# A change to a kernel

A Trainium2 kernel in raw Bass for eight cores. Each change is traced through the code before it is run; then its result is given, and at the end why.

## The inputs

From the reference program:

~~~python
kernel_name = 'mk_seq_preln_d1_jaxref_2048_915ad6'
~~~

The reference program's inputs, by name, type and shape, before any split over the cores:

~~~text
L0_attn_hidden_states: float32 [4, 2048, 2048]
L0_attn_qkv_w: float32 [6144, 2048]
L0_attn_out_w: float32 [2048, 2048]
L0_attn_gate_w: float32 [2048, 2048]
L0_attn_norm_w: float32 [2048]
L0_ffn_Wr: float32 [2048, 7]
L0_ffn_br: float32 [7]
L0_ffn_gate_bias: float32 [7]
L0_ffn_Wup: float32 [7, 2048, 2048]
L0_ffn_bup: float32 [7, 2048]
L0_ffn_Wgate: float32 [7, 2048, 2048]
L0_ffn_bgate: float32 [7, 2048]
L0_ffn_Wdown: float32 [7, 2048, 2048]
L0_ffn_bdown: float32 [7, 2048]
L0_ffn_Wsu: float32 [2048, 2048]
L0_ffn_bsu: float32 [2048]
L0_ffn_Wsg: float32 [2048, 2048]
L0_ffn_bsg: float32 [2048]
L0_ffn_Wsd: float32 [2048, 2048]
L0_ffn_bsd: float32 [2048]
~~~

## The kernel

This version passes the check below. Parts that the changes do not touch are left out, as marked.

~~~python
import contextlib
import itertools
import numpy as np
import concourse.bass as bass
import concourse.mybir as mybir
from concourse.bass_utils import run_bass_kernel_spmd
F32 = mybir.dt.float32
BF16 = mybir.dt.bfloat16
I32 = mybir.dt.int32
AF = mybir.ActivationFunctionType
ALU = mybir.AluOpType
H, D, BS, HID, NE = 32, 64, 256, 2048, 7
T = 1024
EPS = 1e-5
_nc_cache = [None]
def _host_consts():
    base = 1.0 / 2.0 ** (8.0 / H)
    rate = base ** (np.arange(H, dtype=np.float64) + 1.0)
    factor = 1.0 - 0.0 / (H - 1 + 1e-05) + 1e-05
    slope = rate * factor
    r1 = np.arange(1, BS + 1, dtype=np.float64)
# ... lines 22 to 24 left out
    qdF = np.zeros((4, 128, 4 * BS), np.float32)
    for hp in range(16):
        for p_ in range(128):
            qdF[hp // 4, p_, (hp % 4) * BS:(hp % 4 + 1) * BS] = qd[2 * hp + p_ // 64]
    t_ = np.arange(T, dtype=np.float64)
    kdP = np.exp(-slope[None, :] * (T - 1 - t_[:, None])).reshape(8, 128, H).transpose(1, 0, 2)
    kdO = np.tile(kd.T.reshape(2, 128, H), (4, 1, 1)).transpose(1, 0, 2)
    dist = np.arange(BS)[None, :] - np.arange(BS)[:, None]
    ddT = np.zeros((4, 128, 8, 384), np.float64)
# ... lines 34 to 37 left out
    bdv = np.zeros((128, 16), np.float32)
    for ghp in range(16):
        bdv[0:64, ghp] = bd[2 * ghp]
        bdv[64:128, ghp] = bd[2 * ghp + 1]
# ... lines 42 to 58 stand in the diff
        return _nc_cache[0]
    import ml_dtypes
    qdF_h, kdP_h, kdO_h, ddT_h, bdv_h = _host_consts()
    nc = bass.Bass("TRN2", target_bir_lowering=False, dynamic_dma_scratch_size=8192)
    def din(name, shape):
        return nc.dram_tensor("i_" + name, shape, F32, kind="ExternalInput").ap()
# ... lines 65 to 73 left out
    wup_h = din("wup", [NE, 16, 128, 2048])
    wgt_h = din("wgt", [NE, 16, 128, 2048])
    wdn_h = din("wdn", [NE, 4, 4, 128, 2048])
# ... lines 77 to 86 left out
    br_h = din("br", [128, 56])
    gb_h = din("gb", [128, 56])
    y_h = nc.dram_tensor("y", [T, HID], F32, kind="ExternalOutput").ap()
    ident_f_h = nc.inline_tensor(np.eye(128, dtype=np.float32), "identf_inl").ap()
    ident_b_h = nc.inline_tensor(np.eye(128, dtype=ml_dtypes.bfloat16), "identb_inl").ap()
    onesb_h = nc.inline_tensor(np.ones((128, 1), dtype=ml_dtypes.bfloat16), "onesb_inl").ap()
    _bsel = np.zeros((33, 128), dtype=ml_dtypes.bfloat16)
    _bsel[0, :] = 1.0
    _bsel[32, :] = 1.0
# ... lines 96 to 105 stand in the diff
    kdO_hh = nc.inline_tensor(kdO_h, "kdO_inl").ap()
    ddT_hh = nc.inline_tensor(ddT_h.astype(ml_dtypes.bfloat16), "ddT_inl").ap()
    bdv_hh = nc.inline_tensor(bdv_h, "bdv_inl").ap()
    stack = contextlib.ExitStack()
    def sb(name, shp, dt):
        return stack.enter_context(nc.sbuf_tensor(name, shp, dt))
    def psum(name, shp, dt=F32):
        return stack.enter_context(nc.psum_tensor(name, shp, dt))
    def sem(name):
        return stack.enter_context(nc.semaphore(name))
    ident_f = sb("ident_f", [128, 128], F32)
# ... lines 117 to 120 left out
    bgtP = sb("bgtP", [128, 112], F32)
    bsuP = sb("bsuP", [128, 16], F32)
# ... lines 123 to 133 stand in the diff
    R1 = sb("R1", [128, 16384], BF16)
    R2 = sb("R2", [128, 16384], BF16)
# ... lines 136 to 139 left out
    PC = psum("PC", [128, 512])
# ... lines 141 to 145 left out
    PSUM = {"PA": PA, "PC": PC, "PD": PD, "PE": PE_, "PT": PT,
            "PA0": PA[:, 0:512], "PA1": PA[:, 512:1024], "U0": PD[:, 0:512], "U1": PD[:, 512:1024],
            "U2": PE_[:, 0:512], "U3": PE_[:, 512:1024]}
    SAME = {"PA": ("PA0", "PA1"), "PA0": ("PA",), "PA1": ("PA",), "PD": ("U0", "U1"), "PE": ("U2", "U3"),
# ... lines 150 to 171 left out
    xg = xn + [sb(f"xg{i}", [128, 2048], BF16) for i in range(2, 4)]
    ssd = sb("ssd", [128, 8], F32)
    rms8 = sb("rms8", [128, 8], F32)
    rt = sb("rt", [128, 56 * 10], F32)
    sel = sb("sel", [128, 56], BF16)
    rv = sb("rv", [128, 96], F32)
# ... lines 178 to 185 stand in the diff
    probsTb = sb("probsTb", [7, 1024], BF16)
    with contextlib.ExitStack() as resid:
# ... lines 188 to 190 left out
    with contextlib.ExitStack() as experts:
        R4 = experts.enter_context(nc.sbuf_tensor("R4", [128, 16384], BF16))
    with contextlib.ExitStack() as final:
        yb = [final.enter_context(nc.sbuf_tensor(f"yb{i}", [128, 512], F32)) for i in range(4)]
# ... lines 195 to 200 stand in the diff
    kp = [group[0][0], group[0][2]]
    vp = [group[0][1], group[0][3]]
# ... lines 203 to 209 left out
    full = {b: sem("full_" + b) for b in PSUM}
    freed = {b: sem("freed_" + b) for b in PSUM}
    const_in = sem("const_in")
    x_in = [sem(f"x_in{i}") for i in range(4)]
    slot_in = [sem(f"slot_in{i}") for i in range(len(SLOT))]
# ... lines 215 to 230 stand in the diff
    fin_in = [sem(f"fin_in{i}") for i in range(4)]
    yb_step = sem("yb_step")
# ... lines 233 to 244 left out
    v_rt = sem("v_rt")
# ... lines 246 to 252 left out
    lno_sd = sem("lno_sd")
    lno_step = sem("lno_step")
# ... lines 255 to 261 stand in the diff
    slabs = []
    for n in range(4):
# ... lines 264 to 272 left out
    slabs += [(key, src, j % 10 if j % 10 < 2 else j % 10 + 8) for j, (key, src) in enumerate(own)]
    slabs += [(("gate", m), wg_h[m], (m + 2) % 6) for m in range(16)]
# ... lines 275 to 291 stand in the diff
    slab_src = {}
    prior = {}
# ... lines 294 to 300 left out
        in_slot[i] = key
# ... lines 302 to 308 stand in the diff
    OB = ["U0", "U1", "U2", "U3"]
# ... lines 310 to 321 left out
    def wait_full(eng, key):
        bank, n = use[key]
        eng.wait_ge(full[bank], n)
        return PSUM[bank]
    def wait_freed(eng, key):
        bank, n = use[key]
        eng.wait_ge(freed[bank], n)
    def tensor_program(t):
        rot = [0]
        seen = {}
        def begin(bank, key):
            for other in (bank,) + SAME[bank]:
                if nth[other] > seen.get(other, 0):
                    t.wait_ge(freed[other], nth[other])
                    seen[other] = nth[other]
            nth[bank] += 1
            use[key] = (bank, nth[bank])
            return PSUM[bank]
# ... lines 340 to 343 left out
        def project(key, slab, rhs, ready=None, shapes=None):
# ... lines 345 to 347 left out
            P = begin(bank, key)
            for kc in range(16):
                if ready is not None:
                    ready(kc)
                for hh in range(2):
                    dst = P[:, hh * 512:(hh + 1) * 512]
# ... lines 354 to 359 left out
            m.then_inc(full[bank], 1)
            slab_last[slab] = key
        def token_rows(key, bank, stat, slab4, ready=None, shape=None, bias=None):
            P = begin(bank, key)
# ... lines 364 to 374 left out
            m.then_inc(full[bank], 1)
            for q in range(4):
                slab_last[slab4(q)] = key
        def token_pair(e, n, pair, banks, ready=None):
            P = [begin(bank, ("dn", e, n, i)) for i, bank in zip(pair, banks)]
# ... lines 380 to 387 left out
            for k in range(2):
                m[k].then_inc(full[banks[k]], 1)
            for q in range(4):
                slab_last["dn", e, n, q] = ("dn", e, n, pair[1])
        def transposes(key, src, cols, ident, bank="PT"):
            P = begin(bank, key)
            P = PCb if bank == "PC" else P
            for j, c0 in enumerate(cols):
                m = t.transpose(P[:, j * 128:(j + 1) * 128], src[:, c0:c0 + 128], ident[:, :])
            m.then_inc(full[bank], 1)
        def half_chunk(key, bank, slab, hh):
            w = slab_ready(slab)
            P = begin(bank, key)
# ... lines 401 to 404 left out
            m.then_inc(full[bank], 1)
# ... lines 406 to 417 left out
        def prefix_states(n):
# ... lines 419 to 427 left out
            m.then_inc(full["PC"], 1)
# ... lines 429 to 442 left out
        def scores(n, i):
# ... lines 444 to 459 left out
            m.then_inc(full["PA"], 1)
        def mix(n, i):
# ... lines 462 to 472 left out
            for hs in range(2):
# ... lines 474 to 480 left out
                m = t.matmul(PC[b0:b0 + 64, 0:256], S_bf[b0:b0 + 64, (n * 4 + c) * 64:(n * 4 + c + 1) * 64],
                             qqd[b0:b0 + 64, c * 1024 + blk * 256:c * 1024 + (blk + 1) * 256],
                             start=False, stop=True, tile_position=(64, 64) if hs == 1 else None,
                             skip_group_check=True)
# ... lines 485 to 489 left out
            m.then_inc(full["PC"], 1)
# ... lines 491 to 496 left out
        def sum_squares(mc):
# ... lines 498 to 503 left out
            m.then_inc(full["PT"] if mc == 15 else sq_used, 1)
        unit = 0
        for n in range(4):
            for u in range(24):
# ... lines 508 to 515 left out
                if n == 0 and u == 1:
                    t.wait_ge(const_in, CONSTS)
# ... lines 518 to 538 left out
        def logits(tc):
            for h2 in range(2):
                wait_freed(t, ("xnT", tc, h2))
            if tc == 0:
                t.wait_ge(wr_in, 16)
                begin("PC", "logits")
# ... lines 545 to 547 left out
            if tc == 7:
                m.then_inc(full["PC"], 1)
# ... lines 550 to 563 left out
        def gather_T(e, i):
# ... lines 565 to 567 left out
            transposes(("xgT", e, i), xg[b], [((i % 2) * 8 + j) * 128 for j in range(8)], ident_b,
                       "PC" if e == 0 and i % 2 == 1 else "PT")
        for mc in range(ALONE):
            if mc == 2:
                t.wait_ge(v_rt, 13)
                begin("PC", "rank")
                t.matmul(PC[:, 0:56], tri[:, :], sel[:, :], start=True, stop=False, skip_group_check=True)
                for d in range(1, 8):
                    t.matmul(PC[:, d * 7:56], ones[:, :], sel[:, 0:(8 - d) * 7], start=False, stop=(d == 7),
                             skip_group_check=True)
# ... lines 578 to 600 stand in the diff
        shapes = [t.shape_register(i) for i in range(10)]
# ... lines 602 to 609 left out
        def u_ready(kc):
            wait_freed(t, ("up", e, kc))
        def g_ready(kc):
# ... lines 613 to 620 stand in the diff
                    project(("gt", NE, k - 16), ("gt", NE, k - 16), R2, su_ready if k == 16 else None)
        DB = ["PA0", "PA1", "PC"]
        PAIR_BANKS = [("PA0", "PA1"), ("U0", "U1"), ("U2", "U3")]
        turn_db = 0
        for e in range(NE):
            X, U = (R3, R4) if e % 2 == 0 else (R4, R3)
            load_counts(e)
            for i in range(16):
# ... lines 629 to 645 stand in the diff
                t.wait_ge(bsd_done, 4)
                wait_freed(t, ("prT", 0))
                wait_freed(t, ("prT", 1))
            t.matmul(P[:, 0:512], bsel[0:33, :], bsd2[0:33, n * 512:(n + 1) * 512], start=False, stop=False)
            return t.matmul(P[:, 0:512], probsTb[0:7, tc * 128:(tc + 1) * 128],
                            bdnS[:, n * 512:(n + 1) * 512], start=False, stop=True)
        t.wait_ge(sg_done, 16)
        for n in range(4):
            for tc in range(8):
                token_rows(("dn", NE, n, tc), DB[turn_db % 3],
                           lambda kc: R1[:, kc * 1024 + tc * 128:kc * 1024 + (tc + 1) * 128],
                           lambda q: ("dn", NE, n, q), None, None, lambda P: down_bias(P, n, tc))
                turn_db += 1
    def vector_program(v):
        X = mybir.AxisListType.X
# ... lines 661 to 667 left out
        def ln_T_copy(i, h2):
            wait_full(v, ("lnT", i, h2))
            v.tensor_copy(eight(R2 if i < 8 else R1, h2, i % 8), chunks8(PT[:, :])).then_inc(freed["PT"], 1)
        v.memset(epsc[:, 0:1], EPS).then_inc(eps_set, 1)
        for i in range(8):
# ... lines 673 to 679 left out
            v.wait_ge(lnp_step, 4 * i + 3)
# ... lines 681 to 688 stand in the diff
            v.bn_aggr(agg, per512).then_inc(lno_stat, 1)
        def own_pair(p):
# ... lines 691 to 694 left out
            v.scalar_tensor_tensor(nbl[:, i:i + 2], mvl[:, 2 * i:2 * i + 4].rearrange("p (a b) -> p a b", b=2)[:, :, 0],
                                   -1.0, rl[:, i:i + 2], ALU.mult, ALU.mult).then_inc(lno_step, 1)
        def keep_state(n):
# ... lines 698 to 701 left out
            m.then_inc(freed["PC"], 1)
# ... lines 703 to 707 left out
        for u in range(64):
            kind, n, tc = prefix_unit(u)
            if kind == "kp":
                wait_freed(v, (kind, n, tc))
                piece = kp[n % 2][:, tc * 512:(tc + 1) * 512].rearrange("p (h d) -> p h d", d=64)
                v.tensor_tensor(piece, piece, kdP[:, tc * 32 + n * 8:tc * 32 + n * 8 + 8].unsqueeze(2)
                                .broadcast_to([128, 8, 64]), ALU.mult).then_inc(kkd_done, 1)
# ... lines 715 to 722 left out
        def decay_queries(n, c):
# ... lines 724 to 729 left out
            v.tensor_tensor(qqd[:, c * 1024:(c + 1) * 1024].rearrange("p (b t) -> p b t", t=256),
                            q_fm[:, c * 1024:(c + 1) * 1024].rearrange("p (b t) -> p b t", t=256),
                            qdF[:, c * 256:(c + 1) * 256].unsqueeze(1).broadcast_to([128, 4, 256]),
                            ALU.mult).then_inc(qqd_done, 1)
        def mask(n, i):
# ... lines 735 to 740 left out
            v.tensor_tensor(awT[i % 2][:, :].rearrange("p (a b) -> p a b", b=384),
                            PA[:, :].rearrange("p (a b) -> p a b", b=512)[:, :, 0:384],
                            ddT[:, c * 768:(c + 1) * 768].rearrange("p (a b) -> p a b", b=384),
                            ALU.mult).then_inc(freed["PA"], 1)
        def update_state(n, i):
            ch = n * 4 + i % 4
            v.wait_ge(io_read, 12 * n + i + 1)
            for b0 in (0, 64):
                S64 = S_sb[b0:b0 + 64, ch * 64:(ch + 1) * 64]
                m = v.scalar_tensor_tensor(S64, S64, bdv[b0:b0 + 64, ch:ch + 1],
                                           PC[b0:b0 + 64, 256 + b0:320 + b0], ALU.mult, ALU.add)
            m.then_inc(freed["PC"], 1)
# ... lines 753 to 765 left out
        for n in range(4):
            for u in range(24):
                if n == 0 and u == 1:
                    keep_state(3)
                if u in (10, 12, 14, 16):
                    mc = (u - 10) // 2
                    wait_full(v, ("kT", n, mc))
                    if n == 0 and mc == 0:
                        v.wait_ge(const_in, CONSTS)
                    v.tensor_tensor(
# ... lines 776 to 779 left out
                        .unsqueeze(3).broadcast_to([128, 8, 2, 64]), ALU.mult).then_inc(freed["PT"], 1)
                if n >= 1:
                    attend(n - 1, u)
        for u in range(32):
            if u % 2 == 1:
# ... lines 785 to 789 left out
                v.scalar_tensor_tensor(R3c, R3c, nwP[:, mc:mc + 1], sig[mc % 2], ALU.mult, ALU.mult
# ... lines 791 to 794 left out
        def chunk_T(key, dst, h2, t0):
# ... lines 796 to 801 stand in the diff
        for n in range(4):
            for tc in range(8):
                piece = x2[:, tc * 2048 + n * 512:tc * 2048 + (n + 1) * 512]
                P = wait_full(v, ("out", n, tc))
                v.scalar_tensor_tensor(piece, P[:, 0:512], rms8[:, tc:tc + 1], piece, ALU.mult, ALU.add
                                       ).then_inc(freed[use["out", n, tc][0]], 1)
# ... lines 808 to 810 left out
                if n == 3:
# ... lines 812 to 820 left out
                    v.scalar_tensor_tensor(mv[:, tc * 4 + 3:tc * 4 + 4], m0, -1.0, r0,
                                           ALU.mult, ALU.mult).then_inc(st2, 1)
# ... lines 823 to 825 left out
        def tile56(i):
# ... lines 827 to 836 stand in the diff
        v.tensor_tensor(BG, G, gbB[:, :], ALU.add).then_inc(v_rt, 1)
        v.wait_ge(v_rt, 1)
        v.reduce_max(rv[:, 0:8], per_expert(BG), axis=X).then_inc(v_rt, 1)
        v.wait_ge(v_rt, 2)
        v.tensor_tensor(per_expert(TA), per_expert(BG), per_token(0), ALU.is_equal).then_inc(v_rt, 1)
        v.wait_ge(v_rt, 3)
        v.tensor_tensor(TB, TA, rev, ALU.mult).then_inc(v_rt, 1)
        v.wait_ge(v_rt, 4)
        v.reduce_max(rv[:, 8:16], per_expert(TB), axis=X).then_inc(v_rt, 1)
        v.wait_ge(v_rt, 5)
        v.tensor_tensor(per_expert(O1), per_expert(rev), per_token(1), ALU.is_equal).then_inc(v_rt, 1)
        v.wait_ge(v_rt, 6)
        v.scalar_tensor_tensor(BG2, O1, -1e30, BG, ALU.mult, ALU.add).then_inc(v_rt, 1)
        v.wait_ge(v_rt, 7)
        v.reduce_max(rv[:, 16:24], per_expert(BG2), axis=X).then_inc(v_rt, 1)
        v.wait_ge(v_rt, 8)
        v.tensor_tensor(per_expert(TA), per_expert(BG2), per_token(2), ALU.is_equal).then_inc(v_rt, 1)
        v.wait_ge(v_rt, 9)
        v.tensor_tensor(TB, TA, rev, ALU.mult).then_inc(v_rt, 1)
        v.wait_ge(v_rt, 10)
        v.reduce_max(rv[:, 24:32], per_expert(TB), axis=X).then_inc(v_rt, 1)
        v.wait_ge(v_rt, 11)
        v.tensor_tensor(per_expert(O2), per_expert(rev), per_token(3), ALU.is_equal).then_inc(v_rt, 1)
        v.wait_ge(v_rt, 12)
        v.tensor_tensor(sel[:, :], O1, O2, ALU.add).then_inc(v_rt, 1)
        v.tensor_tensor(TA, G, O1, ALU.mult).then_inc(v_rt, 1)
        v.wait_ge(v_rt, 14)
        v.reduce_sum(rv[:, 32:40], per_expert(TA), axis=X).then_inc(v_rt, 1)
        v.tensor_tensor(TB, G, O2, ALU.mult).then_inc(v_rt, 1)
        v.wait_ge(v_rt, 16)
        v.reduce_sum(rv[:, 40:48], per_expert(TB), axis=X).then_inc(v_rt, 1)
# ... lines 868 to 898 stand in the diff
        v.tensor_scalar(nC, nC, 0.0, 128.0, ALU.max, ALU.min).then_inc(v_rt, 1)
        v.tensor_scalar(nE[:, :, 2:10], nE[:, :, 2:10], 511.0, 1.0, ALU.mult, ALU.add).then_inc(v_rt, 1)
        v.wait_ge(v_rt, 32)
        v.reduce_sum(nE[:, :, 0:2], nF[0:1, 96:152].rearrange("o (e h c) -> o e h c", h=2, c=4), axis=X).then_inc(v_rt, 1)
        v.wait_ge(v_rt, 33)
# ... lines 904 to 941 stand in the diff
                    if e or n:
                        v.wait_ge(eo_out[i], 16 * (4 * e + n))
                    v.tensor_copy(eoS[i][:, :], P[:, 0:512]).then_inc(freed[use["dn", e, n, i][0]], 1)
# ... lines 945 to 952 left out
                                        ).then_inc(bsd_done, 1)
# ... lines 954 to 960 stand in the diff
            if j >= 4:
                v.wait_ge(y_out[k], 16 * (j // 4))
            v.scalar_tensor_tensor(yb[k][:, :], ep[0][k][:, :], rv[:, 56 + tc:57 + tc], x2p[k][:, :],
                                   ALU.mult, ALU.add).then_inc(yb_step, 1)
            v.wait_ge(yb_step, 2 * j + 1)
            v.scalar_tensor_tensor(yb[k][:, :], ep[1][k][:, :], rv[:, 64 + tc:65 + tc], yb[k][:, :],
                                   ALU.mult, ALU.add).then_inc(yb_step, 1)
            v.wait_ge(yb_step, 2 * j + 2)
            P = wait_full(v, ("dn", NE, n, tc))
            v.tensor_tensor(yb[k][:, :], yb[k][:, :], P[:, 0:512], ALU.add).then_inc(freed[use["dn", NE, n, tc][0]], 1)
    def scalar_program(a):
        def evict(key, dst, func, **kw):
            P = wait_full(a, key)
            a.activation(dst, P[:, :], func, **kw).then_inc(freed[use[key][0]], 1)
# ... lines 975 to 979 left out
        def ln_T_copy(i):
            wait_full(a, ("lnT", i, 1))
            a.activation(eight(R2, 1, i), chunks8(PCb), AF.Identity).then_inc(freed["PC"], 1)
# ... lines 983 to 1003 left out
        def attend(n, u):
            for i in events_at(u):
                if i >= 1:
                    wait_full(a, ("io", n, i - 1))
                    blk, ch = (i - 1) // 4, n * 4 + (i - 1) % 4
                    a.activation(R3[:, ch * 1024 + blk * 256:ch * 1024 + (blk + 1) * 256], PC[:, 0:256],
                                 AF.Identity).then_inc(io_read if blk < 3 else freed["PC"], 1)
# ... lines 1011 to 1036 left out
        a.activation(ssd[:, :], PTf[:, 0:8], AF.Sqrt, scale=1.0 / 2048.0, bias=epsc[:, 0:1]
                     ).then_inc(freed["PT"], 1)
        def xn_evict(tc):
            wait_full(a, ("xnT", tc, 1))
            a.activation(eight(R1, 1, tc), PT[:, :].rearrange("p (a f) -> p a f", f=128),
                         AF.Identity).then_inc(freed["PT"], 1)
        for tc in range(8):
# ... lines 1044 to 1046 left out
            if tc >= 2:
                a.wait_ge(xn_out[tc % 2], 16 * (tc // 2))
# ... lines 1049 to 1054 left out
        def gated(e, dst, mc):
            evict(("gt", e, mc), dst[:, mc * 1024:(mc + 1) * 1024], AF.Silu,
                  bias=bgtP[:, e * 16 + mc:e * 16 + mc + 1] if e < NE else bsgP[:, mc:mc + 1])
# ... lines 1058 to 1065 stand in the diff
                    gated(NE, R1, k - 16)
        for mc in range(ALONE):
            upped(NE, R2, mc)
            if mc == 3:
                a.wait_ge(v_rt, 18)
                a.activation(rv[:, 56:64], rv[:, 48:56], AF.Sigmoid).then_inc(a_rt, 1)
                a.activation(rv[:, 64:72], rv[:, 48:56], AF.Sigmoid, scale=-1.0).then_inc(a_rt, 1)
        a.wait_ge(x2_out, 128)
        for e in range(NE):
# ... lines 1075 to 1095 stand in the diff
                wait_full(g, ("xgT", e, 2 * (i - 4) + 1))
            elif e > 0:
# ... lines 1098 to 1104 stand in the diff
        def scatters(e, n):
            for i in itertools.chain(*PAIRS):
                wait_freed(g, ("dn", e, n, i))
                g.indirect_dma_start(out=eo_d[n],
                                     out_offset=bass.IndirectOffsetOnAxis(ap=dstI[:, e * 8 + i:e * 8 + i + 1], axis=0),
                                     in_=eoS[i][:, :], in_offset=None,
                                     bounds_check=last_pair, oob_is_err=False).then_inc(eo_out[i], 16)
# ... lines 1112 to 1128 left out
        for j, (key, _) in enumerate(tail):
            if j == 6:
                g.wait_ge(x2_out, 128)
# ... lines 1132 to 1149 stand in the diff
                continue
            if p[0] == "gt" and p[1] < NE - 1 and p[2] == 0:
                for i in range(4):
                    gather(p[1] + 1, i)
            if p[0] == "dn" and p[3] == 0:
# ... lines 1155 to 1159 left out
                if p[1] < NE - 1 and p[2] < 2:
                    gather(p[1] + 1, 2 * p[2] + 4)
                    gather(p[1] + 1, 2 * p[2] + 5)
            load_slab(key)
    def store_y(s, j):
        n, tc = j // 8, j % 8
        wait_freed(s, ("dn", NE, n, tc))
        s.dma_start(out=y_h[tc * 128:(tc + 1) * 128, n * 512:(n + 1) * 512], in_=yb[j % 4][:, :]
                    ).then_inc(y_out[j % 4], 16)
    def sync_program(s):
# ... lines 1170 to 1176 left out
        for i in range(1, 4):
            load_x(i)
# ... lines 1179 to 1186 stand in the diff
            s.dma_start(out=dst[:, :], in_=src).then_inc(const_in, 16)
        for i in range(12, 16):
# ... lines 1189 to 1198 left out
        for tc in range(8):
            wait_freed(s, ("out", 3, tc))
# ... lines 1201 to 1208 stand in the diff
        for i in range(8):
            s.wait_ge(eo_out[i], 16 * 4 * NE)
        s.wait_ge(x2_out, 128)
# ... lines 1212 to 1237 left out
def _prep_host(inputs):
    def tile_w(Wt):
        K, M = Wt.shape
        return np.ascontiguousarray(
            Wt.reshape(16, 128, M // 128, 128).transpose(2, 1, 0, 3).reshape(M // 128, 128, 2048),
            dtype=np.float32)
    def row_w(Wt):
        return np.ascontiguousarray(
            Wt.reshape(4, 4, 128, 4, 512).transpose(3, 0, 2, 1, 4).reshape(4, 4, 128, 2048), dtype=np.float32)
    def col_pack(v):
        return np.ascontiguousarray(np.asarray(v, np.float32).reshape(16, 128).T)
    qkv = np.asarray(inputs["L0_attn_qkv_w"], np.float32).reshape(H, 3, D, HID)
# ... lines 1250 to 1254 left out
    com["wg"] = tile_w(np.ascontiguousarray(np.asarray(inputs["L0_attn_gate_w"], np.float32).T))
    com["wo"] = row_w(np.asarray(inputs["L0_attn_out_w"], np.float32).T)
    Wr = np.asarray(inputs["L0_ffn_Wr"], np.float32)
# ... lines 1258 to 1277 left out
def kernel(**inputs):
# ... lines 1279 to 1281 left out
    zeros = np.zeros((T, HID), np.float32)
# ... lines 1283 to 1295 left out
~~~

## The check

Each version is built for the chip and then run in the instruction-level simulator with its race detector on. The run must end, and the outputs must be finite and agree with the reference within bounds. A version can fail by a data race, a semaphore race, a deadlock, NaN or inf, wrong values, a read of memory that it has not written, or a refusal by the build. The simulator fills memory that was never written with NaN and refuses most reads of bytes that still belong to an earlier tile.

## Change 1, to the kernel above

~~~diff
--- before.py
+++ after.py
@@ -42,17 +42,15 @@
     return (qdF, np.ascontiguousarray(kdP.reshape(128, 256), dtype=np.float32),
             np.ascontiguousarray(kdO.reshape(128, 256), dtype=np.float32), ddT.reshape(4, 128, 3072), bdv)
 def _route_consts():
-    rc = np.zeros((128, 140), np.float32)
+    rc = np.zeros((128, 129), np.float32)
     for tc in range(8):
         for e in range(NE):
             rc[:, tc * 7 + e] = NE - e
-            rc[:, 56 + tc * 7 + e] = e * 1024
+            rc[:, 56 + tc * 7 + e] = tc
     for j in range(8):
-        rc[:, 132 + j] = 128.0 * (2 * (j % 4) + j // 4)
-    p_ = np.arange(128)
-    for tc in range(8):
-        rc[:, 116 + tc] = tc * 128 + p_
-        rc[:, 124 + tc] = 1024 + tc * 128 + p_
+        rc[:, 112 + j] = 128.0 * (2 * (j % 4) + j // 4)
+        rc[:, 120 + j] = 2 * (j % 4) + j // 4
+    rc[:, 128] = np.arange(128)
     return rc
 def build_nc():
     if _nc_cache[0] is not None:
@@ -96,10 +94,10 @@
     bsel_h = nc.inline_tensor(_bsel, "bsel_inl").ap()
     tri_h = nc.inline_tensor(np.triu(np.ones((128, 128)), 1).astype(ml_dtypes.bfloat16), "tri_inl").ap()
     ones_h = nc.inline_tensor(np.ones((128, 128), dtype=ml_dtypes.bfloat16), "ones_inl").ap()
+    iota1_h = nc.inline_tensor(np.tile(np.arange(1, 129), (128, 1)).astype(ml_dtypes.bfloat16), "iota1_inl").ap()
     rc_h = nc.inline_tensor(_route_consts(), "rc_inl").ap()
     x2_d = nc.dram_tensor("x2_d", [T, HID], F32).ap()
     xn_d = nc.dram_tensor("xn_d", [T, HID], BF16).ap()
-    tab_d = nc.dram_tensor("tab_d", [NE * 1024, 1], F32).ap()
     eo_d = [nc.dram_tensor(f"eo_d{n}", [2 * T, 512], F32).ap() for n in range(4)]
     qdF_hh = nc.inline_tensor(qdF_h, "qdF_inl").ap()
     kdP_hh = nc.inline_tensor(kdP_h, "kdP_inl").ap()
@@ -123,11 +121,11 @@
     bsgP = sb("bsgP", [128, 16], F32)
     brB = sb("brB", [128, 56], F32)
     gbB = sb("gbB", [128, 56], F32)
-    rc = sb("rc", [128, 140], F32)
+    rc = sb("rc", [128, 129], F32)
     tri = sb("tri", [128, 128], BF16)
     ones = sb("ones", [128, 128], BF16)
     bsel = sb("bsel", [33, 128], BF16)
-    tabL = sb("tabL", [56, 128], F32)
+    iota1 = sb("iota1", [128, 128], BF16)
     nF = sb("nF", [1, 152], F32)
     wrS = sb("wrS", [128, 112], BF16)
     epsc = sb("epsc", [128, 1], F32)
@@ -178,8 +176,9 @@
     st = sb("st", [128, 192], F32)
     mv = sb("mv", [128, 32], F32)
     sd = sb("sd", [128, 8], F32)
-    idx = sb("idx", [128, 16], I32)
-    idxb = [sb(f"idxb{i}", [128, 16], I32) for i in range(3)]
+    rank_i = [sb(f"rank_i{i}", [128, 56], I32) for i in range(3)]
+    rank_f = [sb(f"rank_f{i}", [128, 56], F32) for i in range(3)]
+    rank_q = sb("rank_q", [128, 56], BF16)
     nI = sb("nI", [1, 84], I32)
     dstI = sb("dstI", [128, 56], I32)
     tokI = sb("tokI", [128, 56], I32)
@@ -195,6 +194,8 @@
         x2p = [final.enter_context(nc.sbuf_tensor(f"x2p{i}", [128, 512], F32)) for i in range(4)]
         ep = [[final.enter_context(nc.sbuf_tensor(f"ep{j}_{i}", [128, 512], F32)) for i in range(4)]
               for j in range(2)]
+    placeL = [xg[2][:, i * 1024:i * 1024 + 896] for i in range(2)]
+    placeV = xg[3][:, 0:1344]
     SLOT = ring + slot26 + slot6 + [R2[:, i * 2048:(i + 1) * 2048] for i in range(8)]
     SLOT += [qqd[:, 0:2048], qqd[:, 2048:4096]]
     SLOT += [group[1][2 + i // 2][:, (i % 2) * 2048:(i % 2 + 1) * 2048] for i in range(4)]
@@ -215,16 +216,14 @@
     x2_in = sem("x2_in")
     x2_out = sem("x2_out")
     xn_out = [sem("xn_out0"), sem("xn_out1")]
-    tab_zero = sem("tab_zero")
     bsd_in = sem("bsd_in")
     bsd_done = sem("bsd_done")
     st2 = sem("st2")
     a_st2 = sem("a_st2")
     xn_done = sem("xn_done")
-    tab_clear = sem("tab_clear")
-    tab_put = sem("tab_put")
-    tab_in = sem("tab_in")
-    tab_idx = sem("tab_idx")
+    nF_clear = sem("nF_clear")
+    place_done = sem("place_done")
+    place_used = sem("place_used")
     xg_zero = sem("xg_zero")
     xg_in = [sem(f"xg_in{i}") for i in range(4)]
     eo_out = [sem(f"eo_out{i}") for i in range(8)]
@@ -255,7 +254,7 @@
     ident_in = sem("ident_in")
     io_read = sem("io_read")
     rms_step = sem("rms_step")
-    ALONE = 13
+    ALONE = 7
     nth = {b: 0 for b in PSUM}
     use = {}
     slab_last = {}
@@ -275,17 +274,23 @@
     slabs += [(("out", n, q), wo_h[n, q], j + 10 if j < 8 else (j - 8 if j < 14 else j - 4))
               for j, (n, q) in enumerate(itertools.product(range(4), range(4)))]
     shared = [(("up", NE, m), wsu_h[m]) for m in range(16)] + [(("gt", NE, m), wsg_h[m]) for m in range(16)]
-    def shared_after(e, stage):
-        k = ALONE + 3 * e + stage
-        return [k] if k < 32 else []
+    SPOTS = [(e, 0, i) for e in range(1, NE) for i in (7, 15)]
+    SPOTS += [(e, 1, i) for e in range(1, NE) for i in (7, 15)]
+    SPOTS += [(e, 2, i) for e in range(1, NE - 1) for i in (1, 3)]
+    SPOTS.sort()
+    def shared_after(e, stage, i):
+        if (e, stage, i) not in SPOTS:
+            return []
+        n, k = 32 - ALONE, SPOTS.index((e, stage, i))
+        return [ALONE + j for j in range(n) if j * len(SPOTS) // n == k]
     tail = shared[:ALONE]
     for e in range(NE):
-        tail += [(("up", e, m), wup_h[e, m]) for m in range(16)]
-        tail += [shared[k] for k in shared_after(e, 0)]
-        tail += [(("gt", e, m), wgt_h[e, m]) for m in range(16)]
-        tail += [shared[k] for k in shared_after(e, 1)]
-        tail += [(("dn", e, n, q), wdn_h[e, n, q]) for n in range(4) for q in range(4)]
-        tail += [shared[k] for k in shared_after(e, 2)]
+        for m in range(16):
+            tail += [(("up", e, m), wup_h[e, m])] + [shared[k] for k in shared_after(e, 0, m)]
+        for m in range(16):
+            tail += [(("gt", e, m), wgt_h[e, m])] + [shared[k] for k in shared_after(e, 1, m)]
+        for n in range(4):
+            tail += [(("dn", e, n, q), wdn_h[e, n, q]) for q in range(4)] + [shared[k] for k in shared_after(e, 2, n)]
     tail += [(("dn", NE, n, q), wsd_h[n, q]) for n in range(4) for q in range(4)]
     slabs += [(key, src, j % 10) for j, (key, src) in enumerate(tail)]
     slot_of = {}
@@ -302,7 +307,7 @@
     PAIRS = [(0, 7), (4, 3), (1, 6), (5, 2)]
     consts = [(kdO, kdO_hh), (bdv, bdv_hh), (ident_f, ident_f_h), (onesb, onesb_h),
               (nwP, nwP_h), (bupP, bupP_h), (bgtP, bgtP_h), (bsuP, bsuP_h), (bsgP, bsgP_h),
-              (brB, br_h), (gbB, gb_h), (rc, rc_h), (tri, tri_h), (ones, ones_h), (bsel, bsel_h)]
+              (brB, br_h), (gbB, gb_h), (rc, rc_h), (iota1, iota1_h), (tri, tri_h), (ones, ones_h), (bsel, bsel_h)]
     CONSTS = 16 * len(consts)
     PROJ = ["PD", "PE"]
     PB = ["U0", "U1", "U2", "U3", "PA0", "PA1"]
@@ -578,23 +583,28 @@
                 for d in range(8):
                     m = t.matmul(PC[:, 64:71], ones[:, :], sel[:, d * 7:(d + 1) * 7], start=(d == 0), stop=(d == 7))
                 m.then_inc(full["PC"], 1)
-            if mc == 5:
-                t.wait_ge(v_rt, 38)
-                for pa in range(2):
-                    P = begin(("PA0", "PA1")[pa], ("prT", pa))
-                    for j in range(4):
-                        tc = 4 * pa + j
-                        m = t.transpose(P[0:7, j * 128:(j + 1) * 128], rt[:, 7 * 56 + tc * 7:7 * 56 + (tc + 1) * 7],
-                                        ident_f[:, :])
-                    m.then_inc(full[("PA0", "PA1")[pa]], 1)
-            if mc == 10:
-                t.wait_ge(tab_in, 16)
+            if mc == 4:
+                t.wait_ge(v_rt, 28)
                 begin("PC", "tab")
-                t.transpose(PC[:, 0:56], tabL[0:56, :], ident_f[0:56, 0:56]).then_inc(full["PC"], 1)
+                for tc in range(8):
+                    t.wait_ge(place_done, tc + 1)
+                    for e in range(NE):
+                        m = t.matmul(PC[:, e * 24:(e + 1) * 24], placeL[tc % 2][:, e * 128:(e + 1) * 128],
+                                     placeV[:, (tc * 7 + e) * 24:(tc * 7 + e + 1) * 24],
+                                     start=(tc == 0 and e == 0), stop=(tc == 7), skip_group_check=True)
+                    m.then_inc(place_used if tc < 7 else full["PC"], 1)
             project(("up", NE, mc), ("up", NE, mc), R1)
             if mc >= ALONE - 2:
                 for i in range(8):
                     gather_T(0, 8 * (mc - ALONE + 2) + i)
+        t.wait_ge(v_rt, 44)
+        for pa in range(2):
+            P = begin(("PA0", "PA1")[pa], ("prT", pa))
+            for j in range(4):
+                tc = 4 * pa + j
+                m = t.transpose(P[0:7, j * 128:(j + 1) * 128], rt[:, 7 * 56 + tc * 7:7 * 56 + (tc + 1) * 7],
+                                ident_f[:, :])
+            m.then_inc(full[("PA0", "PA1")[pa]], 1)
         regs = [t.alloc_register(f"cnt{i}") for i in range(12)]
         one = t.alloc_register("one")
         t.reg_mov(one, 1)
@@ -613,8 +623,8 @@
             t.wait_ge(g_done, 16 * e + kc + 1)
         def su_ready(kc):
             wait_freed(t, ("up", NE, kc))
-        def beside(e, stage):
-            for k in shared_after(e, stage):
+        def beside(e, stage, i):
+            for k in shared_after(e, stage, i):
                 if k < 16:
                     project(("up", NE, k), ("up", NE, k), R1)
                 else:
@@ -629,17 +639,17 @@
                 wait_freed(t, ("xgT", e, i))
             for mc in range(16):
                 project(("up", e, mc), ("up", e, mc), X, None, shapes[0:2])
-            beside(e, 0)
+                beside(e, 0, mc)
             for mc in range(16):
                 project(("gt", e, mc), ("gt", e, mc), U, u_ready if mc == 0 else None, shapes[0:2])
-            beside(e, 1)
+                beside(e, 1, mc)
             for n in range(4):
                 for p, pair in enumerate(PAIRS):
                     token_pair(e, n, pair, PAIR_BANKS[turn_db % 3], g_ready if n == 0 and p == 0 else None)
                     turn_db += 1
                     if e < NE - 1:
                         gather_T(e + 1, n * 4 + p)
-            beside(e, 2)
+                beside(e, 2, n)
         def down_bias(P, n, tc):
             if n == 0 and tc == 0:
                 t.wait_ge(bdn_in, 16)
@@ -681,8 +691,7 @@
             v.scalar_tensor_tensor(nbl[:, i:i + 1], mvl[:, 2 * i:2 * i + 1], -1.0, rl[:, i:i + 1],
                                    ALU.mult, ALU.mult).then_inc(lnp_step, 1)
         ln_T_copy(7, 0)
-        v.memset(tabL[:, :], 8192.0).then_inc(tab_clear, 1)
-        v.memset(nF[:, :], 1.0).then_inc(tab_clear, 1)
+        v.memset(nF[:, :], 1.0).then_inc(nF_clear, 1)
         def own_stats(i):
             agg, per512 = ln_stats(i, lno_stat)
             v.wait_ge(lno_stat, 2 * (i - 8) + 1)
@@ -796,6 +805,8 @@
             wait_full(v, key)
             bank = use[key][0]
             v.tensor_copy(eight(dst, h2, t0), chunks8(PCb if bank == "PC" else PT[:, :])).then_inc(freed[bank], 1)
+        for i in range(2, 4):
+            v.memset(xg[i][:, :], 0.0).then_inc(xg_zero, 1)
         v.wait_ge(x2_in, 128)
         v.wait_ge(rms_step, 1)
         k2 = 0
@@ -827,10 +838,12 @@
             return rt[:, i * 56:(i + 1) * 56]
         def per_expert(ap):
             return ap.rearrange("p (a e) -> p a e", e=7)
+        def per8(ap):
+            return ap.rearrange("p (e j) -> p e j", j=8)
         def per_token(i):
             return rv[:, i * 8:(i + 1) * 8].unsqueeze(2).broadcast_to([128, 8, 7])
         G, BG, TA, TB, O1, O2, RK, PRB, BG2 = [tile56(i) for i in range(9)]
-        rev, base = rc[:, 0:56], rc[:, 56:112]
+        rev, tile_no = rc[:, 0:56], rc[:, 56:112]
         wait_full(v, "logits")
         v.tensor_tensor(G, PC[:, 0:56], brB[:, :], ALU.add).then_inc(freed["PC"], 1)
         wait_freed(v, "logits")
@@ -868,31 +881,38 @@
         v.wait_ge(v_rt, 17)
         v.tensor_sub(rv[:, 48:56], rv[:, 32:40], rv[:, 40:48]).then_inc(v_rt, 1)
         wait_full(v, "rank")
-        v.tensor_tensor(RK, PC[:, 0:56], base, ALU.add).then_inc(v_rt, 1)
+        v.tensor_copy(rank_i[0][:, :], PC[:, 0:56]).then_inc(v_rt, 1)
         v.tensor_copy(nF[0:1, 84:91], PC[0:1, 64:71]).then_inc(freed["PC"], 1)
         v.wait_ge(v_rt, 19)
-        v.tensor_tensor(TA, RK, O1, ALU.mult).then_inc(v_rt, 1)
-        v.wait_ge(v_rt, 20)
-        v.reduce_sum(rv[:, 72:80], per_expert(TA), axis=X).then_inc(v_rt, 1)
-        v.tensor_tensor(TB, RK, O2, ALU.mult).then_inc(v_rt, 1)
-        v.wait_ge(v_rt, 22)
-        v.reduce_sum(rv[:, 80:88], per_expert(TB), axis=X).then_inc(v_rt, 1)
-        v.wait_ge(v_rt, 23)
-        v.tensor_copy(idxb[0][:, :], rv[:, 72:88]).then_inc(v_rt, 1)
+        v.tensor_scalar(rank_i[1][:, :], rank_i[0][:, :], 127, None, ALU.bitwise_and).then_inc(v_rt, 1)
+        v.tensor_scalar(rank_i[2][:, :], rank_i[0][:, :], 7, None, ALU.logical_shift_right).then_inc(v_rt, 1)
+        v.wait_ge(v_rt, 21)
+        v.tensor_copy(rank_f[0][:, :], rank_i[1][:, :]).then_inc(v_rt, 1)
+        v.tensor_copy(rank_f[1][:, :], rank_i[2][:, :]).then_inc(v_rt, 1)
+        v.scalar_tensor_tensor(rank_f[2][:, :], O2, 8.0, tile_no, ALU.mult, ALU.add).then_inc(v_rt, 1)
         v.wait_ge(v_rt, 24)
-        v.tensor_scalar(idxb[1][:, :], idxb[0][:, :], 0x80, 2, ALU.bitwise_and, ALU.logical_shift_left).then_inc(v_rt, 1)
-        v.tensor_scalar(idxb[2][:, :], idxb[0][:, :], 1, 0x180, ALU.logical_shift_right, ALU.bitwise_and).then_inc(v_rt, 1)
+        v.scalar_tensor_tensor(rank_q[:, :], rank_f[0][:, :], 1.0, sel[:, :], ALU.add, ALU.mult).then_inc(v_rt, 1)
+        pV = placeV.rearrange("p (c k) -> p c k", k=24)
+        v.wait_ge(xg_zero, 2)
+        v.tensor_tensor(pV[:, :, 16:24], rank_f[1][:, :].unsqueeze(2).broadcast_to([128, 56, 8]),
+                        rc[:, 120:128].unsqueeze(1).broadcast_to([128, 56, 8]), ALU.is_equal).then_inc(v_rt, 1)
         v.wait_ge(v_rt, 26)
-        v.tensor_tensor(idxb[1][:, :], idxb[1][:, :], idxb[2][:, :], ALU.bitwise_or).then_inc(v_rt, 1)
-        v.wait_ge(v_rt, 27)
-        v.scalar_tensor_tensor(idx[:, :], idxb[0][:, :], 0x1C7F, idxb[1][:, :], ALU.bitwise_and, ALU.bitwise_or
-                               ).then_inc(v_rt, 1)
+        v.tensor_scalar(pV[:, :, 0:8], pV[:, :, 16:24], rc[:, 128:129], None, ALU.mult).then_inc(v_rt, 1)
+        v.tensor_tensor(pV[:, :, 8:16], pV[:, :, 16:24], rank_f[2][:, :].unsqueeze(2).broadcast_to([128, 56, 8]),
+                        ALU.mult).then_inc(v_rt, 1)
+        for tc in range(8):
+            if tc >= 2:
+                v.wait_ge(place_used, tc - 1)
+            v.tensor_tensor(placeL[tc % 2].rearrange("p (e q) -> p e q", q=128),
+                            iota1[:, :].unsqueeze(1).broadcast_to([128, 7, 128]),
+                            rank_q[:, tc * 7:(tc + 1) * 7].unsqueeze(2).broadcast_to([128, 7, 128]),
+                            ALU.is_equal).then_inc(place_done, 1)
         nE = nF[0:1, 0:84].rearrange("o (e c) -> o e c", c=12)
         nC = nF[0:1, 96:152].rearrange("o (e c) -> o e c", c=8)
         nT = nF[0:1, 84:91].unsqueeze(2).broadcast_to([1, 7, 8])
-        first = rc[0:1, 132:140].unsqueeze(1).broadcast_to([1, 7, 8])
+        first = rc[0:1, 112:120].unsqueeze(1).broadcast_to([1, 7, 8])
         wait_freed(v, "rank")
-        v.wait_ge(tab_clear, 2)
+        v.wait_ge(nF_clear, 1)
         v.tensor_tensor(nC, nT, first, ALU.subtract).then_inc(v_rt, 1)
         v.tensor_tensor(nE[:, :, 2:10], nT, first, ALU.is_gt).then_inc(v_rt, 1)
         v.wait_ge(v_rt, 30)
@@ -904,38 +924,47 @@
         v.tensor_scalar(nE[:, :, 0:2], nE[:, :, 0:2], 1.0, None, ALU.max).then_inc(v_rt, 1)
         v.wait_ge(v_rt, 34)
         v.tensor_copy(nI[0:1, :], nF[0:1, 0:84]).then_inc(v_rt, 1)
+        wait_full(v, "tab")
+        tabs = PC[:, 0:168].rearrange("p (e k) -> p e k", k=24)
+        v.tensor_copy(per8(BG2), tabs[:, :, 0:8]).then_inc(v_rt, 1)
+        v.tensor_scalar(per8(TB), tabs[:, :, 16:24], -8192.0, 8192.0, ALU.mult, ALU.add).then_inc(v_rt, 1)
+        v.wait_ge(v_rt, 36)
+        v.scalar_tensor_tensor(per8(TA), tabs[:, :, 8:16], 128.0, per8(BG2), ALU.mult, ALU.add).then_inc(freed["PC"], 1)
+        v.wait_ge(v_rt, 37)
+        wait_freed(v, "tab")
+        v.tensor_tensor(TA, TA, TB, ALU.add).then_inc(v_rt, 1)
+        v.wait_ge(v_rt, 38)
+        v.tensor_copy(dstI[:, :], TA).then_inc(v_rt, 1)
+        v.tensor_scalar(TB, TA, 1024.0, -1024.0, ALU.is_ge, ALU.mult).then_inc(v_rt, 1)
+        v.wait_ge(v_rt, 40)
+        v.tensor_tensor(tokI[:, :], TB, TA, ALU.add).then_inc(v_rt, 1)
         v.wait_ge(a_rt, 2)
         v.tensor_tensor(per_expert(PRB), per_expert(O1), per_token(7), ALU.mult).then_inc(v_rt, 1)
+        v.wait_ge(v_rt, 41)
         v.tensor_tensor(per_expert(TA), per_expert(O2), per_token(8), ALU.mult).then_inc(v_rt, 1)
-        v.wait_ge(v_rt, 37)
+        v.wait_ge(v_rt, 43)
         v.tensor_tensor(PRB, PRB, TA, ALU.add).then_inc(v_rt, 1)
         v.wait_ge(x2_out, 128)
-        for i in range(2, 4):
-            v.memset(xg[i][:, :], 0.0).then_inc(xg_zero, 1)
-        for pa in range(2):
-            P = wait_full(v, ("prT", pa))
-            v.tensor_copy(probsTb[0:7, pa * 512:(pa + 1) * 512], P[0:7, 0:512]).then_inc(freed[use["prT", pa][0]], 1)
-        wait_full(v, "tab")
-        v.tensor_copy(dstI[:, :], PC[:, 0:56]).then_inc(tab_idx, 1)
-        v.tensor_scalar(TB, PC[:, 0:56], 1024.0, -1024.0, ALU.is_ge, ALU.mult).then_inc(tab_idx, 1)
-        v.wait_ge(tab_idx, 2)
-        v.tensor_tensor(tokI[:, :], TB, PC[:, 0:56], ALU.add).then_inc(freed["PC"], 1)
-        def beside(e, stage):
-            for k in shared_after(e, stage):
+        def beside(e, stage, i):
+            for k in shared_after(e, stage, i):
                 if k >= 16:
                     R1c = R1[:, (k - 16) * 1024:(k - 15) * 1024]
                     wait_freed(v, ("gt", NE, k - 16))
                     v.tensor_tensor(R1c, R1c, R2[:, (k - 16) * 1024:(k - 15) * 1024], ALU.mult).then_inc(sg_done, 1)
         for i in range(16):
             chunk_T(("xgT", 0, i), R3, i % 2, i // 2)
+        for pa in range(2):
+            P = wait_full(v, ("prT", pa))
+            v.tensor_copy(probsTb[0:7, pa * 512:(pa + 1) * 512], P[0:7, 0:512]).then_inc(freed[use["prT", pa][0]], 1)
         for e in range(NE):
             X_, U = (R3, R4) if e % 2 == 0 else (R4, R3)
-            beside(e, 0)
+            for mc in range(16):
+                beside(e, 0, mc)
             for mc in range(16):
                 Gc = X_[:, mc * 1024:(mc + 1) * 1024]
                 wait_freed(v, ("gt", e, mc))
                 v.tensor_tensor(Gc, Gc, U[:, mc * 1024:(mc + 1) * 1024], ALU.mult).then_inc(g_done, 1)
-            beside(e, 1)
+                beside(e, 1, mc)
             for n in range(4):
                 for j, i in enumerate(itertools.chain(*PAIRS)):
                     P = wait_full(v, ("dn", e, n, i))
@@ -954,7 +983,7 @@
                     if e < NE - 1 and j % 2 == 1:
                         k = n * 4 + j // 2
                         chunk_T(("xgT", e + 1, k), U, k % 2, k // 2)
-            beside(e, 2)
+                beside(e, 2, n)
         for j, (n, tc) in enumerate(itertools.product(range(4), range(8))):
             k = j % 4
             v.wait_ge(fin_in[k], 48 * (j // 4 + 1))
@@ -1058,8 +1087,8 @@
         def upped(e, dst, mc):
             evict(("up", e, mc), dst[:, mc * 1024:(mc + 1) * 1024], AF.Identity,
                   bias=bupP[:, e * 16 + mc:e * 16 + mc + 1] if e < NE else bsuP[:, mc:mc + 1])
-        def beside(e, stage):
-            for k in shared_after(e, stage):
+        def beside(e, stage, i):
+            for k in shared_after(e, stage, i):
                 if k < 16:
                     upped(NE, R2, k)
                 else:
@@ -1075,21 +1104,21 @@
             X_, U = (R3, R4) if e % 2 == 0 else (R4, R3)
             for mc in range(16):
                 upped(e, U, mc)
-            beside(e, 0)
+                beside(e, 0, mc)
             for mc in range(16):
                 gated(e, X_, mc)
-            beside(e, 1)
-            beside(e, 2)
+                beside(e, 1, mc)
+            for n in range(4):
+                beside(e, 2, n)
     def gpsimd_program(g):
         def load_slab(key):
             i = slot_of[key]
             if prior[key] is not None:
                 wait_full(g, slab_last[prior[key]])
             g.dma_start(out=SLOT[i][:, :], in_=slab_src[key]).then_inc(slot_in[i], 16)
-        last_row, last_pair, last_place = [g.alloc_register(f"bound{i}") for i in range(3)]
+        last_row, last_pair = [g.alloc_register(f"bound{i}") for i in range(2)]
         g.reg_mov(last_row, T - 1)
         g.reg_mov(last_pair, 2 * T - 1)
-        g.reg_mov(last_place, NE * 1024 - 1)
         def gather(e, i):
             b = i % 4
             if i >= 4:
@@ -1098,7 +1127,9 @@
                 wait_full(g, ("xgT", e - 1, 2 * (i + 4) + 1))
             elif i == 0:
                 g.wait_ge(xg_zero, 2)
-                wait_freed(g, "tab")
+                g.wait_ge(v_rt, 41)
+                g.wait_ge(xn_out[0], 64)
+                g.wait_ge(xn_out[1], 64)
             g.indirect_dma_start(out=xg[b][:, :], out_offset=None, in_=xn_d,
                                  in_offset=bass.IndirectOffsetOnAxis(ap=tokI[:, e * 8 + i:e * 8 + i + 1], axis=0),
                                  bounds_check=last_row, oob_is_err=False).then_inc(xg_in[b], 16)
@@ -1132,18 +1163,9 @@
                 g.wait_ge(xn_out[0], 64)
                 g.wait_ge(xn_out[1], 64)
                 wait_full(g, ("xnT", 7, 1))
-            if j == 10:
-                g.wait_ge(v_rt, 28)
-                g.wait_ge(tab_zero, 16)
-                g.wait_ge(const_in, CONSTS)
-                for c in range(16):
-                    g.indirect_dma_start(out=tab_d,
-                                         out_offset=bass.IndirectOffsetOnAxis(ap=idx[:, c:c + 1], axis=0),
-                                         in_=rc[:, 116 + c:117 + c], in_offset=None,
-                                         bounds_check=last_place, oob_is_err=False).then_inc(tab_put, 16)
-            if j in (20, 22):
+            if j in (ALONE + 7, ALONE + 9):
                 for i in range(4):
-                    gather(0, 2 * (j - 20) + i)
+                    gather(0, 2 * (j - ALONE - 7) + i)
             p = prior[key]
             if p is None:
                 load_slab(key)
@@ -1179,8 +1201,6 @@
         for i in range(4, 8):
             load_x(i)
         s.dma_start(out=kdP[:, :], in_=kdP_hh).then_inc(kdP_in, 16)
-        s.wait_ge(tab_clear, 1)
-        s.dma_start(out=tab_d.rearrange("(r c) o -> r (c o)", c=128), in_=tabL[:, :]).then_inc(tab_zero, 16)
         for i in range(8, 12):
             load_x(i)
         for dst, src in consts:
@@ -1201,8 +1221,6 @@
             s.dma_start(out=x2_d[tc * 128:(tc + 1) * 128, :], in_=x2[:, tc * 2048:(tc + 1) * 2048]).then_inc(x2_out, 16)
             s.wait_ge(xn_done, tc + 1)
             s.dma_start(out=xn_d[tc * 128:(tc + 1) * 128, :], in_=xn[tc % 2][:, :]).then_inc(xn_out[tc % 2], 16)
-        s.wait_ge(tab_put, 256)
-        s.dma_start(out=tabL[:, :], in_=tab_d.rearrange("(r c) o -> r (c o)", c=128)).then_inc(tab_in, 16)
         s.wait_ge(sg_done, 16)
         for i in (0, 32):
             s.dma_start(out=bsdF[i:i + 1, :], in_=bsd_h).then_inc(bsd_in, 16)
~~~

### Trace

1. Hunks in order.
- `_route_consts`: `rc` goes from 140 to 129 columns: `rev` 0:56, tile number 56:112, thresholds 112:120, block numbers 120:128, partition number 128.
- DRAM and SBUF: `tab_d`, `tabL`, `idx`, `idxb` go; `iota1`, `rank_i`, `rank_f`, `rank_q` come; `placeL` and `placeV` are views of `xg[2]` and `xg[3]`.
- Semaphores: the `tab_*` family goes; `nF_clear`, `place_done`, `place_used` come.
- `ALONE` 13 to 7; `SPOTS` and a three-argument `shared_after`; `tail` interleaves differently.
- Tensor: "tab" becomes 56 matmuls at `mc == 4`; `prT` moves after the loop; `beside` moves inside the loops.
- Vector: `xg` memsets move earlier; routing is rewritten; the `prT` copies move after the e=0 `chunk_T`.
- Scalar: `beside` order.
- GpSimd: scatter to `tab_d` removed, gather waits changed, j spots `ALONE + 7` and `ALONE + 9`.
- Sync: two tab DMAs removed.

2. Count of `v_rt`. Through `sel` 13, the subtraction 18. `rank_i[0]` 19, `rank_i[1]`, `rank_i[2]` 20–21, `rank_f` 22–24, `rank_q` 25, `pV[16:24]` 26, the other `pV` parts 27–28, `nC`/`nE` 29–30, 31, 32, reduce 33, max 34, `nI` 35, `BG2` 36, `TB` 37; the `TA` step increments `freed["PC"]` instead; `TA` sum 38, `dstI` 39, `TB` 40, `tokI` 41, `PRB` 42, `TA` 43, `PRB` 44. Every wait (19, 21, 24, 26, 30, 32, 33, 34, 36, 37, 38, 40, 41, 43) covers the last producer needed. Outside waits: tensor 28 and 44, GpSimd 41, scalar 18. `nI` stays at 35. All increments sit on one engine's compute instructions, so no count is ambiguous.

3. Are the reused scratch tiles safe? `TB` at 37 follows its reader at 17, already waited for. `TB` at 40 overwrites after `wait_ge(v_rt, 38)`, which covers its reader. `TA` at 43 overwrites after 41, which covers `tokI`; `dstI` at 39 is below that. `BG2` was last read at 9. All close.

4. Does the placement give the old table? The old code moved rank bit 7 to bit 9 and bits 8–9 to 7–8, so block b sat in column j = 4*(b&1) + (b>>1). The new `rc[:, 120 + j] = 2 * (j % 4) + j // 4` is the inverse: j=0→0, j=4→1, j=7→7. `placeL` is `iota1` (1..128) equal to `(rank&127 + 1)*sel`; an unselected token gives 0, which never matches. `placeV` holds p (≤127), tile + 8*O2 (≤15) and the indicator, all exact in bf16. The result is 128*(tc+8*O2)+p, i.e. tc*128+p or 1024 more, as in the removed `rc` columns. Empty slots give 8192; `tokI` is then 7168, above `T - 1`, and `dstI` is above `2 * T - 1`, so both are dropped as with the old 8192 fill.

5. PSUM. 7*24 = 168 fp32 columns fit one bank. Only tc=0, e=0 has `start`. The Trainium skill's "PSUM — Partial Sum Buffer" states that this clears the bits of the whole bank over the written quadrants; M is 128, so all four. e=1 then overwrites on clear bits, and tc=1..7 add. `begin("PC", "tab")` waits for `freed` of "rank". Reads occur after `wait_full(v, "tab")`. The `TA` step has one PSUM input, `BG2` being in SBUF. PC is released by the third reader, whose predecessor at 37 runs earlier on the same queue; the same skill page calls the VectorE queue strict FIFO, so the earlier read precedes the release.

6. Place handshake. Vector tc=0 and 1 go freely; tc=2 waits `place_used` 1, tc=7 waits 6. Tensor waits `place_done` tc+1 and raises `place_used` for tc 0..6. Slot tc%2 is rewritten only after its matmuls. No circular wait. Each slice is 896 wide at offset 0 or 1024 of 2048; 56*24 = 1344 fits `xg[3]`.

7. Who writes `xg[2]`, `xg[3]` around this? Memset, then `v.wait_ge(xg_zero, 2)`, then place writes, matmul reads, then gathers. The gather waits `v_rt` 41, downstream of `full["PC"]` after the last matmul. Rows a gather skips now hold finite placement values rather than zero; their expert rows reach only out-of-bounds `dstI`, so nothing lands. `xn_out` waits at 64 cover the `xn_d` rows, and j == 6 already waits `wait_full(g, ("xnT", 7, 1))`.

8. Could the early phase deadlock? Tail j=10..13 reuse slots of shared up 0..3, so GpSimd reaches j=14 after project mc=3. There it waits 41, which needs "tab" at mc=4, in front of which nothing depends on a gather. j=15 waits project 5, which precedes `gather_T(0, 0..7)`. j=16 issues gathers 4..7, waiting on `xgT` 1..7, and only then the load that needs project 6. `gather_T(0, 8..15)` follows. Tensor then waits 44, needing `a_rt` 2 from scalar at mc=3, which is under 7. Vector does 16 `chunk_T` before the `prT` copies, tensor issues in that order. Closes.

9. Are all shared projects placed? 34 `SPOTS`, n=25; j*34//25 is strictly increasing: 0, 1, 2, ..., 24→32. Indices 30..33 are e=6, so k=31 falls at (6,1,7). k=16 (j=9) is index 12, (3,0,7), after all up. Tensor, scalar and tail use the same order. Vector runs stage 0 entries before the e products; it waits there only for scalar, and the up projections do not need vector. `sg_done` still reaches 16 before e=6's down stage. Where vector waits `bsd_in` is left out; the loop there is the down loop.

10. Stage 2 insertions: a project on PD after n=1 waits for the U0/U1 copies, which wait `eo_out` of n=0. The scatter lines sit under `p[0] == "dn" and p[3] == 0`, partly left out; the prior dn n=0, q=0 precedes the shared prior, so a scatter of n=0 placed there is issued first. No cycle appears in the printed lines.

11. Constants and space. `iota1` is in `consts`, and `CONSTS` follows the list; vector waits it at kT. Old GpSimd `const_in` wait went with its only reader of `rc`. Space per partition: +256+672+672+112, −512−64−192−44, net +900 bytes; the total cannot be formed from printed lines.

12. Operands: int32 and/shift by immediates, a `[128, 1]` fp32 pointer scalar, bf16 outputs of compares; none on GpSimd with PSUM. No fault was found. The riskiest new access is the gather into `xg[2]` over `placeL`, closed by `g.wait_ge(v_rt, 41)`. The remaining doubt is the 900 bytes and the left-out scatter lines. The forecast is a pass.

Verdict before the run: it passes the check (chance of passing: 82 in 100).

### Result

The version passed the check. It also gave the right result on a Trainium2 chip.

## Why change 1 passed

A near version deadlocked:

~~~text
DeadlockException: Deadlock detected!
simulate(): machine quiescent with 5 timeline(s) still parked — deadlock:
  Core 0: PE waits for DVE, DVE waits for PE.
  Core 0: PE is stuck at I-8582 (EventSemaphore, just before kernel.py:401): freed_PT (Sem115) is 57 and must be >= 58. DVE I-26436 (TensorCopy, kernel.py:808) would add 1, but comes 6 instructions after I-26430, where DVE is stuck; 103 more instructions would add to it.
  Core 0: DVE is stuck at I-26430 (EventSemaphore, just before kernel.py:950): full_PA0 (Sem105) is 15 and must be >= 16. PE I-8643 (Matmult, kernel.py:602) would add 1, but comes 61 instructions after I-8582, where PE is stuck; 48 more instructions would add to it.
[cut]
~~~

From that version to this one:

~~~diff
--- before.py
+++ after.py
@@ -594,17 +594,16 @@
                                      start=(tc == 0 and e == 0), stop=(tc == 7), skip_group_check=True)
                     m.then_inc(place_used if tc < 7 else full["PC"], 1)
-            if mc == 6:
-                t.wait_ge(v_rt, 44)
-                for pa in range(2):
-                    P = begin(("PA0", "PA1")[pa], ("prT", pa))
-                    for j in range(4):
-                        tc = 4 * pa + j
-                        m = t.transpose(P[0:7, j * 128:(j + 1) * 128], rt[:, 7 * 56 + tc * 7:7 * 56 + (tc + 1) * 7],
-                                        ident_f[:, :])
-                    m.then_inc(full[("PA0", "PA1")[pa]], 1)
             project(("up", NE, mc), ("up", NE, mc), R1)
             if mc >= ALONE - 2:
                 for i in range(8):
                     gather_T(0, 8 * (mc - ALONE + 2) + i)
+        t.wait_ge(v_rt, 44)
+        for pa in range(2):
+            P = begin(("PA0", "PA1")[pa], ("prT", pa))
+            for j in range(4):
+                tc = 4 * pa + j
+                m = t.transpose(P[0:7, j * 128:(j + 1) * 128], rt[:, 7 * 56 + tc * 7:7 * 56 + (tc + 1) * 7],
+                                ident_f[:, :])
+            m.then_inc(full[("PA0", "PA1")[pa]], 1)
         regs = [t.alloc_register(f"cnt{i}") for i in range(12)]
         one = t.alloc_register("one")
@@ -946,7 +945,4 @@
         v.wait_ge(v_rt, 43)
         v.tensor_tensor(PRB, PRB, TA, ALU.add).then_inc(v_rt, 1)
-        for pa in range(2):
-            P = wait_full(v, ("prT", pa))
-            v.tensor_copy(probsTb[0:7, pa * 512:(pa + 1) * 512], P[0:7, 0:512]).then_inc(freed[use["prT", pa][0]], 1)
         v.wait_ge(x2_out, 128)
         def beside(e, stage, i):
@@ -958,4 +954,7 @@
         for i in range(16):
             chunk_T(("xgT", 0, i), R3, i % 2, i // 2)
+        for pa in range(2):
+            P = wait_full(v, ("prT", pa))
+            v.tensor_copy(probsTb[0:7, pa * 512:(pa + 1) * 512], P[0:7, 0:512]).then_inc(freed[use["prT", pa][0]], 1)
         for e in range(NE):
             X_, U = (R3, R4) if e % 2 == 0 else (R4, R3)
~~~

The fragile place is the order of the router-probability transposes `("prT", pa)` against the first expert's gathers. Tensor's `gather_T(0, i)` uses PT for even `i` and PC for odd `i`, and each bank returns only when vector runs `chunk_T(("xgT", 0, i), ...)`. Vector's queue runs in order, so anything placed ahead of those copies must not need tensor work placed behind the gathers.

In this version tensor finishes the loop, with `gather_T(0, 0..15)` at `mc` 5 and 6, and only then does `t.wait_ge(v_rt, 44)` and the `prT` transposes. Vector matches: 16 `chunk_T`, then `wait_full(v, ("prT", pa))`.

The near version had tensor issue `prT` at `mc == 6`, behind the first eight `gather_T` at `mc == 5`, while vector copied `prT` ahead of every `chunk_T` of an `xgT` chunk. The message shows the cycle. PE is stuck with `freed_PT` at 57, needing 58, which DVE's I-26436 would add six instructions after its stall. DVE is stuck with `full_PA0` at 15, needing 16, which PE's I-8643 would add 61 instructions after its stall. The stalled transpose is likely `gather_T(0, 2)`, the second to need PT.

The rule comes from the code and the message: two in-order queues deadlock when one, stalled for a bank, holds behind it the work that the other waits for ahead of that bank's release.

The trace in hindsight. The forecast was right. Step 8 decided it: it puts `gather_T` before the wait for 44 and pairs "16 `chunk_T` before the `prT` copies" with tensor's order, which is exactly what the near version broke. Step 2 has one false list: "Outside waits: tensor 28 and 44" leaves out the printed `t.wait_ge(v_rt, 13)` before "rank"; 13 is still reached at `sel`, so nothing changes. Step 10 rested on left-out scatter and bank-choice lines. The pass settles that doubt in the simulator and the 900 added bytes of step 11 for the build. Step 12 named the gather into `xg[2]` as riskiest; the near run shows the `prT` order was a place where it broke.

To carry over. When a handshake between two in-order engines is moved in one program, check that neither engine, stalled for a bank, holds behind it the work that the other waits for ahead of that bank's release, here `prT` against the `xgT` chunks.
